# A change to a kernel

A Trainium2 kernel in raw Bass. Each change is traced through the code before it is run; then its result is given, and at the end why.

## The inputs

From the reference program:

~~~python
kernel_name = 'mk_adaln_d1_jaxref_r8_ed7e6e'
~~~

The reference program's inputs, by name, type and shape:

~~~text
L0_attn_x: float32 [16, 512, 128]
L0_attn_norm_g: float32 [128]
L0_attn_norm_b: float32 [128]
L0_attn_f_Win: float32 [512, 128]
L0_attn_f_convw: float32 [256, 1, 4]
L0_attn_f_convb: float32 [256]
L0_attn_f_Wx: float32 [40, 256]
L0_attn_f_Wdt: float32 [256, 8]
L0_attn_f_bdt: float32 [256]
L0_attn_f_Alog: float32 [256, 16]
L0_attn_f_D: float32 [256]
L0_attn_f_Wout: float32 [128, 256]
L0_attn_b_Win: float32 [512, 128]
L0_attn_b_convw: float32 [256, 1, 4]
L0_attn_b_convb: float32 [256]
L0_attn_b_Wx: float32 [40, 256]
L0_attn_b_Wdt: float32 [256, 8]
L0_attn_b_bdt: float32 [256]
L0_attn_b_Alog: float32 [256, 16]
L0_attn_b_D: float32 [256]
L0_attn_b_Wout: float32 [128, 256]
L0_ffn_gate_w: float32 [128, 8]
L0_ffn_ew1: float32 [8, 128, 256]
L0_ffn_ew2: float32 [8, 128, 256]
L0_ffn_ew3: float32 [8, 256, 128]
L0_ffn_sw1: float32 [128, 256]
L0_ffn_sw2: float32 [128, 256]
L0_ffn_sw3: float32 [256, 128]
L0_c: float32 [16, 128]
L0_wmod: float32 [128, 768]
~~~

## The kernel

This version passes the check below. Parts that the changes do not touch are left out, as marked.

~~~python
import concourse.bass as bass
from concourse import mybir
from contextlib import ExitStack
NB, T, D = 16, 512, 128
P = 128
NT = T // P
E = 2 * D
NH = E // P
N = 16
R = 8
TAPS = 4
NX = 8
NE = NX + 1
HID = 2 * D
EPS = 1e-5
STEPS = 2 * N
PAD = TAPS - 1
KINDS = 6
XN = 0
U, DTR, BCP, DT, Z, VT = 0, 2, 3, 4, 6, 8
PREP = 10
POSTF = 1 + 2 * PREP
PIECES = POSTF + NH
POSTB, PROJ, H2T, GATE, DOWN = 0, 2, 3, 4, 5
PREP_SLOT = (20, 4)
U_AT, DTR_AT, DT_AT, Z_AT, V_AT, VT_AT = 0, 3, 4, 6, 7, 8
LN_SLOT, XN_SLOT, RES_SLOT = 14, 19, 19
POST_F_SLOT = 17
POSTB_SLOT, PROJ_SLOT, FX_SLOT, LN3_SLOT, H2T_SLOT, GATE_SLOT = 1, 4, 5, 6, 8, 9
UP_SLOT, DOWN_SLOT = 9, 13
def piece(d, kind, half=0):
    return 1 + PREP * d + kind + half
def up_at(slot):
    k = slot - UP_SLOT
    return k if 0 <= k < 2 * NE else None
def down_at(slot):
    e, odd = divmod(slot - DOWN_SLOT, 2)
    return e if 0 <= e < NE and not odd else None
ORDER = [NX] + list(range(NX))
def adaln_mamba_moe(nc, t, out):
    f32, u32 = mybir.dt.float32, mybir.dt.uint32
    ALU, ACT = mybir.AluOpType, mybir.ActivationFunctionType
    ctx = ExitStack()
    with ctx:
        def sb(name, shape, dt=f32):
            return ctx.enter_context(nc.sbuf_tensor(name, shape, dt))
        def ps(name, shape):
            return ctx.enter_context(nc.psum_tensor(name, shape, f32))
        def sem(name):
            return ctx.enter_context(nc.semaphore(name))
        ident = sb("ident", [P, P])
# ... lines 52 to 59 left out
        wcT = [sb(f"wcT{d}", [D, NH, TAPS, P]) for d in range(2)]
        wzT = [sb(f"wzT{d}", [D, NH, P]) for d in range(2)]
        wxT = [sb(f"wxT{d}", [P, NH, R + 2 * N]) for d in range(2)]
        wdtT = [sb(f"wdtT{d}", [R, NH, P]) for d in range(2)]
# ... lines 64 to 88 left out
        th = sb("th", [P, 2, T])
        u = [sb(f"u{d}", [P, NH, T]) for d in range(2)]
        zs = [sb(f"zs{d}", [P, NH, T]) for d in range(2)]
        dtr = sb("dtr", [R, T])
        bc = [sb(f"bc{d}", [P, NT, 2 * N]) for d in range(2)]
        xb = sb("xb", [P, NH, T])
        ab = sb("ab", [P, NH, T])
        dt_ = [sb(f"dt{d}", [P, NH, T]) for d in range(2)]
        v = xb
        vT = [sb(f"vT{d}", [P, NT, E]) for d in range(2)]
        bt = sb("bt", [P, 2, NT, E])
        a = [sb(f"a{d}", [P, 2, NH, T]) for d in range(2)]
        h = sb("h", [P, 2, NH, T])
        acc = [sb(f"acc{d}", [P, NT, E]) for d in range(2)]
        def part(buf, rows, lo, shape):
            flat = buf.rearrange("p a b c -> p (a b c)") if len(buf.shape) == 4 else buf.rearrange("p a b -> p (a b)")
            size = 1
            for k in shape:
                size *= k
            flat = flat[0:rows, lo:lo + size]
            if len(shape) == 1:
                return flat
            if len(shape) == 2:
                return flat.rearrange("p (a b) -> p a b", b=shape[1])
            return flat.rearrange("p (a b c) -> p a b c", b=shape[1], c=shape[2])
        win_tap = [part(bt[:, :, :, :], P, d * NH * TAPS * D, [NH, TAPS, D]) for d in range(2)]
# ... lines 115 to 144 left out
        act = sb("act", [P, 2, 2, T])
        facc = sb("facc", [P, NT, D])
        osb = sb("osb", [P, NT, D])
        psB = ps("psB", [P, NH * T])
        psH = ps("psH", [P, NT * E])
        psP = ps("psP", [P, T])
        F0 = ps("F0", [P, T])
        F1 = ps("F1", [P, T])
        F2 = ps("F2", [P, T])
        mod_dram = nc.dram_tensor("mod_table", (NB, KINDS * D), f32, kind="Internal").ap()
        loaded = sem("loaded")
        const_ok = sem("const_ok")
        ident_ok = sem("ident_ok")
        taps_ok = sem("taps_ok")
        wt_tr = sem("wt_tr")
        wt_ev = sem("wt_ev")
# ... lines 161 to 173 left out
        pP_full = sem("pP_full")
        pP_free = sem("pP_free")
        th_s = sem("th_s")
        silu_s = sem("silu_s")
        sp_s = sem("sp_s")
        dt_s = sem("dt_s")
        v_s = sem("v_s")
        bt_s = sem("bt_s")
        pB_full = sem("pB_full")
        a_s = sem("a_s")
        h_s = sem("h_s")
        pH_full = sem("pH_full")
# ... lines 186 to 207 left out
        GATES = 13
        GATE_D = 6
        LOADS = 16 * 29
        MOD_STEPS = 12
        CONSTS = 8
        block = ctx.enter_context(nc.Block())
        def wait(eng, s, value):
            if not (isinstance(value, int) and value <= 0):
                eng.wait_ge(s, value)
        def passes(eng, body):
            body(0, True, False, False)
            body(1, True, True, False)
            with eng.Fori(2, NB - 1) as b:
                body(b, True, True, False)
            body(NB - 1, True, True, True)
            body(NB, False, True, True)
        @block.sync
        def _(sp):
# ... lines 226 to 257 left out
            def load(b):
                wait(sp, rN_s, 2 * b)
                sp.dma_start(x[:, :, :], t["x"][bass.ds(b, 1)].rearrange("a (k p) d -> p (a k) d", p=P))\
                    .then_inc(x_in, 16)
                row = mod_dram[bass.ds(b, 1), 0:3 * D].broadcast_to([P, 3 * D])
                sp.dma_start(modA[:, :, :].rearrange("p k d -> p (k d)"), row).then_inc(modA_in, 16)
            load(0)
            def body(b, scan, ffn, last):
                if ffn:
                    fb = b - 1
                    wait(sp, o_s, 2 * fb)
                    row = mod_dram[bass.ds(fb, 1), 2 * D:6 * D].broadcast_to([P, 4 * D])
                    sp.dma_start(modF[:, :, :].rearrange("p k d -> p (k d)"), row).then_inc(modF_in, 16)
                if scan and not last:
                    load(b + 1)
                if ffn:
                    sp.wait_ge(o_s, 2 * fb + 2)
                    sp.dma_start(out[bass.ds(fb, 1)].rearrange("a (k p) d -> p (a k) d", p=P), osb[:, :, :])\
                        .then_inc(out_d, 16)
            passes(sp, body)
            sp.wait_ge(out_d, 16 * NB)
        @block.gpsimd
        def _(pool):
# ... lines 281 to 285 left out
            g.iota(iota8[:, :], pattern=[[1, NX]], base=0, channel_multiplier=0,
                   allow_small_or_imprecise_dtypes=True).then_inc(const_ok, 1)
            g.memset(mhalf[:, :], -0.5).then_inc(const_ok, 1)
            def over_tiles(row):
                return row.unsqueeze(1).broadcast_to([P, NT, D])
            def bmul(step, d, n):
                wait(pool, pB_full, step - 1)
                if n == 0:
                    wait(pool, pP_free, PIECES * bmul.b + piece(d, VT, 1) + 1)
                g.tensor_tensor(bt[:, n % 2, :, :], vT[d][:, :, :],
                                bc[d][:, :, n:n + 1].broadcast_to([P, NT, E]), ALU.mult).then_inc(bt_s, 1)
            def rsqrt(dst, src):
                return g.tensor_tensor(dst, src, mhalf[:, :], ALU.pow)
            def norms(b, slot):
                if slot == LN_SLOT:
                    if isinstance(b, int) and b == 0:
                        pool.wait_ge(const_ok, CONSTS)
                    pool.wait_ge(lnA, 20 * b + 10)
                    rsqrt(rstd[:, :], stat[:, :, 3]).then_inc(rstdA, 1)
                if slot == LN_SLOT + 2:
                    pool.wait_ge(zA, 8 * b + 4)
                    pool.wait_ge(modA_in, 16 * b + 16)
                    wait(pool, pP_full, PIECES * (b - 1) + XN + 1)
                    g.tensor_tensor(xn[:, :, :], z1[:, :, :], over_tiles(modA[:, 1, :]), ALU.mult).then_inc(h1_s, 1)
                    pool.wait_ge(h1_s, 2 * b + 1)
                    g.tensor_tensor(z1[:, :, :], xn[:, :, :], over_tiles(modA[:, 0, :]), ALU.add).then_inc(h1_s, 1)
                if slot == LN_SLOT + 3:
                    pool.wait_ge(lnA, 20 * b + 20)
                    rsqrt(rstd[:, :], stat[:, :, 3]).then_inc(rstdA, 1)
                if slot == RES_SLOT:
                    wait(pool, rC_s, b)
                    g.tensor_tensor(rN[:, :, :], z1[:, :, :], over_tiles(modA[:, 2, :]), ALU.mult).then_inc(rN_s, 1)
                    pool.wait_ge(rN_s, 2 * b + 1)
                    pool.wait_ge(x_in, 16 * b + 16)
                    g.tensor_tensor(rN[:, :, :], rN[:, :, :], x[:, :, :], ALU.add).then_inc(rN_s, 1)
            def make_v(b, d):
                pool.wait_ge(dt_s, 2 * b + d + 1)
                wait(pool, pP_full, PIECES * (b - 1) + piece(1, VT, 1) + 1 if d == 0
                     else PIECES * b + piece(0, VT, 1) + 1)
                g.tensor_tensor(v[:, :, :], u[d][:, :, :], dt_[d][:, :, :], ALU.mult).then_inc(v_s, 1)
            def gate_y(b, d, half):
                if d == 0:
                    pool.wait_ge(pP_free, PIECES * b + POSTF + half + 1)
                    wait(pool, F2_full, (DOWN + NE) * (b - 1) + PROJ + 1)
                else:
                    pool.wait_ge(F2_free, (DOWN + 1) * b + POSTB + half + 1)
                g.tensor_tensor(yg[d][:, half, :], yt[d][:, :], zs[d][:, half, :], ALU.mult).then_inc(yg_s[d], 1)
            def ffn_side(fb, slot):
                if slot - POSTB_SLOT in (1, 2):
                    gate_y(fb, 1, slot - POSTB_SLOT - 1)
                if slot == FX_SLOT:
                    pool.wait_ge(F2_free, (DOWN + 1) * fb + PROJ + 1)
                    pool.wait_ge(rC_s, fb + 1)
                    wait(pool, o_s, 2 * fb)
                    g.tensor_tensor(x2[:, :, :], fx[:, :, :], rC[:, :, :], ALU.add).then_inc(x2_s, 1)
                if slot == LN3_SLOT:
                    pool.wait_ge(lnF, 10 * fb + 10)
                    rsqrt(rstdF[:, :], statF[:, :, 3]).then_inc(rstdF_s, 1)
                if slot == LN3_SLOT + 1:
                    pool.wait_ge(zF_s, NT * fb + NT)
                    g.tensor_tensor(fx[:, :, :], zF[:, :, :], over_tiles(modF[:, 2, :]), ALU.mult).then_inc(h2_s, 1)
                    pool.wait_ge(h2_s, 2 * fb + 1)
                    g.tensor_tensor(zF[:, :, :], fx[:, :, :], over_tiles(modF[:, 1, :]), ALU.add).then_inc(h2_s, 1)
                k = up_at(slot - 2)
                if k is not None:
                    at = 2 * NE * fb + k
                    pool.wait_ge(pf_s, at + 1)
                    pool.wait_ge(F1_free, at + 1)
                    wait(pool, F2_full, (DOWN + NE) * fb + DOWN + k // 2 - 1 if k >= 4 else (DOWN + NE) * fb)
                    g.tensor_tensor(act[:, k // 2 % 2, k % 2, :], pf[:, k % 2, :], gf[:, k % 3, :], ALU.mult)\
                        .then_inc(act_s, 1)
                if slot == STEPS - 1:
                    pool.wait_ge(facc_s, NX * NT * fb + NX * NT)
                    g.tensor_tensor(fx[:, :, :], facc[:, :, :], over_tiles(modF[:, 3, :]), ALU.mult).then_inc(o_s, 1)
                    pool.wait_ge(o_s, 2 * fb + 1)
                    wait(pool, out_d, 16 * fb)
                    g.tensor_tensor(osb[:, :, :], fx[:, :, :], x2[:, :, :], ALU.add).then_inc(o_s, 1)
            def side(b, slot, prep_b, prep_f, post_f):
                if post_f and slot - POST_F_SLOT in (1, 2):
                    gate_y(b, 0, slot - POST_F_SLOT - 1)
                if prep_f is not None:
                    norms(prep_f, slot)
                    if slot == PREP_SLOT[0] + V_AT:
                        make_v(prep_f, 0)
                if prep_b and slot == PREP_SLOT[1] + V_AT:
                    make_v(b, 1)
            for slot in range(STEPS):
                side(-1, slot, False, 0, False)
            bmul.b = 0
            bmul(0, 0, 0)
            def body(b, scan, ffn, last):
                for slot in range(STEPS):
                    if scan:
                        nxt = slot + 1
                        if nxt < STEPS:
                            bmul.b = b
                            bmul(STEPS * b + nxt, nxt // N, nxt % N)
                        elif not last:
                            bmul.b = b + 1
                            bmul(STEPS * b + nxt, 0, 0)
                    if scan:
                        side(b, slot, True, None if last else b + 1, True)
                    if ffn:
                        ffn_side(b - 1, slot)
            passes(pool, body)
        @block.scalar
        def _(act_e):
# ... lines 393 to 398 left out
            for d in range(2):
                s.activation(aneg[d][:, :, :], aneg[d][:, :, :], ACT.Copy, scale=-1.0).then_inc(halved, 1)
                s.activation(convb[d][:, :], convb[d][:, :], ACT.Copy, scale=0.5).then_inc(halved, 1)
            s.activation(w3[:, :, :, :], w3[:, :, :, :], ACT.Copy, scale=0.5).then_inc(halved, 1)
            for d in range(2):
                act_e.wait_ge(wt_tr, d + 1)
                s.activation(wcT[d][:, :, :, :], psB[:, 0:NH * TAPS * P], ACT.Copy).then_inc(wt_ev, 1)
                s.activation(wzT[d][:, :, :], psH[:, 0:NH * P], ACT.Copy).then_inc(wt_ev, 1)
                s.activation(wxT[d][:, :, :], psH[:, 2 * P:4 * P].rearrange("p (k c) -> p k c", c=P)[:, :, 0:R + 2 * N],
                             ACT.Copy).then_inc(wt_ev, 1)
                s.activation(wdtT[d][:, :, :], psH[0:R, 4 * P:6 * P], ACT.Copy).then_inc(wt_ev, 1)
                s.activation(woutT[d][:, :, :], psH[:, 6 * P:8 * P], ACT.Copy).then_inc(wt_ev, 1)
            act_e.wait_ge(c_step, 3)
            s.activation(cT[:, :], F0[:, 0:NB], ACT.Copy).then_inc(c_step, 1)
            act_e.wait_ge(halved, 7)
            def exps(step, b, d, n):
                wait(act_e, h_s, step - 1)
                if n == 0:
                    act_e.wait_ge(dt_s, 2 * b + d + 1)
                lo, hi = (1, T) if d == 0 else (0, T - 1)
                for half in range(NH):
                    s.activation(a[d][:, n % 2, half, lo:hi], dt_[d][:, half, lo:hi], ACT.Exp,
                                 scale=aneg[d][:, half, n:n + 1]).then_inc(a_s, 1)
            def take(b, pos):
                act_e.wait_ge(pP_full, PIECES * b + pos + 1)
            def silu(b, d, kind, half):
                k = 8 * b + 4 * d + (0 if kind == U else 2) + half
                take(b, piece(d, kind, half))
                wait(act_e, silu_s, k - 1)
                if kind == U:
                    s.activation(xh[:, half, :], psP[:, :], ACT.Identity, scale=0.5,
                                 bias=convb[d][:, half:half + 1]).then_inc(pP_free, 1)
                else:
                    s.activation(xh[:, half, :], psP[:, :], ACT.Copy, scale=0.5).then_inc(pP_free, 1)
                act_e.wait_ge(pP_free, PIECES * b + piece(d, kind, half) + 1)
                s.activation(th[:, half, :], xh[:, half, :], ACT.Tanh).then_inc(th_s, 1)
            def prep(b, d, k):
                if k - U_AT in (0, 1):
                    silu(b, d, U, k - U_AT)
                if k == DTR_AT:
                    take(b, piece(d, DTR))
                    s.activation(dtr[:, :], psP[0:R, :], ACT.Copy).then_inc(pP_free, 1)
                    take(b, piece(d, BCP))
                    s.activation(bc[d][:, :, :], psP[:, 0:NT * 2 * N], ACT.Copy).then_inc(pP_free, 1)
                if k - DT_AT in (0, 1):
                    half = k - DT_AT
                    q = 5 * (2 * b + d)
                    take(b, piece(d, DT, half))
                    wait(act_e, dt_s, 2 * b + d)
                    wait(act_e, pP_free, PIECES * b + piece(0, VT, 1) + 1 if d else PIECES * (b - 1) + piece(1, VT, 1) + 1)
                    s.activation(xb[:, half, :], psP[:, :], ACT.Identity,
                                 bias=bdt[d][:, half:half + 1]).then_inc(pP_free, 1)
                    act_e.wait_ge(pP_free, PIECES * b + piece(d, DT, half) + 1)
                    s.activation(ab[:, half, :], xb[:, half, :], ACT.Abs).then_inc(sp_s, 1)
                    act_e.wait_ge(sp_s, q + 2 * half + 1)
                    s.activation(ab[:, half, :], ab[:, half, :], ACT.Exp, scale=-1.0).then_inc(sp_s, 1)
                    if half == 1:
                        act_e.wait_ge(sp_s, q + 4)
                        s.activation(ab[:, :, :], ab[:, :, :], ACT.Ln, bias=1.0).then_inc(sp_s, 1)
                if k - VT_AT in (0, 1):
                    half = k - VT_AT
                    take(b, piece(d, VT, half))
                    s.activation(vT[d][:, :, half * P:half * P + P], psP[:, :].rearrange("p (k c) -> p k c", c=P),
                                 ACT.Copy).then_inc(pP_free, 1)
                if k - Z_AT in (0, 1):
                    silu(b, d, Z, k - Z_AT)
            def side(b, slot, prep_b, prep_f):
                if prep_f is not None:
                    if slot == XN_SLOT:
                        take(prep_f, XN)
                        s.activation(xnT[:, PAD:PAD + T], psP[:, :], ACT.Identity, scale=norm[:, 0:1],
                                     bias=norm[:, 1:2]).then_inc(pP_free, 1)
                    prep(prep_f, 0, slot - PREP_SLOT[0])
                if prep_b:
                    prep(b, 1, slot - PREP_SLOT[1])
            def ffn_side(fb, slot):
                if slot == H2T_SLOT:
                    act_e.wait_ge(F2_full, (DOWN + NE) * fb + H2T + 1)
                    s.activation(h2T[:, :], F2[:, :], ACT.Copy).then_inc(F2_free, 1)
                if slot == GATE_SLOT + 2:
                    act_e.wait_ge(gate_s, GATES * fb + GATE_D)
                    s.activation(ge[:, :], gd[:, :], ACT.Exp).then_inc(ge_s, 1)
                k = up_at(slot)
                if k is not None:
                    at = 2 * NE * fb + k
                    act_e.wait_ge(F0_full, at + 1)
                    wait(act_e, pf_s, at - 1)
                    s.activation(tf[:, k % 2, :], F0[:, :], ACT.Tanh, scale=0.5).then_inc(F0_free, 1)
                    s.activation(hf[:, k % 2, :], F0[:, :], ACT.Copy).then_inc(F0_free, 1)
                    act_e.wait_ge(F1_full, at + 1)
                    wait(act_e, act_s, at - 2)
                    s.activation(gf[:, k % 3, :], F1[:, :], ACT.Copy).then_inc(F1_free, 1)
                if down_at(slot) == 0:
                    act_e.wait_ge(F2_full, (DOWN + NE) * fb + DOWN + 1)
                    wait(act_e, o_s, 2 * fb)
                    s.activation(facc[:, :, :], F2[:, :], ACT.Copy).then_inc(F2_free, 1)
# ... lines 495 to 498 left out
            def body(b, scan, ffn, last):
                for slot in range(STEPS):
                    nxt = slot + 1
                    if scan and nxt < STEPS:
                        exps(STEPS * b + nxt, b, nxt // N, nxt % N)
                    elif scan and not last:
                        exps(STEPS * b + nxt, b + 1, 0, 0)
                    if scan:
                        if slot == FX_SLOT + 2:
                            wait(act_e, x2_s, b)
                            act_e.wait_ge(rN_s, 2 * b + 2)
                            s.activation(rC[:, :, :], rN[:, :, :], ACT.Copy).then_inc(rC_s, 1)
                        side(b, slot, True, None if last else b + 1)
                    if ffn:
                        ffn_side(b - 1, slot)
            passes(act_e, body)
        @block.vector
        def _(dve):
            w = nc.vector
            w.memset(xnT[:, 0:PAD], 0.0).then_inc(const_ok, 1)
            w.memset(xnT[:, PAD + T:], 0.0).then_inc(const_ok, 1)
            for ring in range(2):
                w.memset(a[0][:, ring, :, 0:1], 0.0).then_inc(const_ok, 1)
                w.memset(a[1][:, ring, :, T - 1:T], 0.0).then_inc(const_ok, 1)
            dve.wait_ge(loaded, LOADS)
            for d in range(2):
                for half in range(NH):
                    for j in range(TAPS):
                        w.tensor_scalar(win_tap[d][:, half, j, :], win_nat[d][:, half, :],
                                        convw[d][:, half, j:j + 1], None, ALU.mult).then_inc(taps_ok, 1)
            dve.wait_ge(c_step, 1)
            w.scalar_tensor_tensor(c_silu[:, :], c_th[:, :], 1.0, c_nat[:, :], ALU.add, ALU.mult).then_inc(c_step, 1)
# ... lines 531 to 540 left out
            w.tensor_scalar(gabs[:, :, :], gabs[:, :, :], 0.25, None, ALU.max).then_inc(mod_v, 1)
            w.tensor_scalar(gsgn[:, :, :], gsgn[:, :, :], -1.0, None, ALU.add).then_inc(mod_v, 1)
            dve.wait_ge(mod_v, KINDS + 4)
            for k in range(2):
                w.tensor_tensor(mod[:, 2 + 3 * k, :], gsgn[:, k, :], gabs[:, k, :], ALU.mult).then_inc(mod_v, 1)
            dve.wait_ge(mod_v, MOD_STEPS)
            def scan(step, d, n):
                dve.wait_ge(pB_full, step + 1)
                dve.wait_ge(a_s, NH * (step + 1))
                wait(dve, pH_full, step - 1)
                order = slice(None) if d == 0 else slice(None, None, -1)
                w.tensor_tensor_scan(h[:, n % 2, :, :].rearrange("p k t -> p (k t)")[:, order],
                                     a[d][:, n % 2, :, :].rearrange("p k t -> p (k t)")[:, order],
                                     psB[:, order], 0.0, ALU.mult, ALU.add).then_inc(h_s, 1)
            def read_out(step, d, n, b):
                dve.wait_ge(pH_full, step + 1)
                wait(dve, acc_s, NT * step)
                if n == 0:
                    if d == 0:
                        wait(dve, pP_full, PIECES * (b - 1) + POSTF + NH)
                    else:
                        wait(dve, F2_full, (DOWN + NE) * (b - 1) + POSTB + NH)
                for i in range(NT):
                    dst, src = acc[d][:, i, :], psH[:, i * E:i * E + E]
                    c = bc[d][:, i, N + n:N + n + 1]
                    if n == 0:
                        w.tensor_scalar(dst, src, c, None, ALU.mult).then_inc(acc_s, 1)
                    else:
                        w.scalar_tensor_tensor(dst, src, c, dst, ALU.mult, ALU.add).then_inc(acc_s, 1)
            def statistics(x_, st_, stat_, sig, q):
                for i in range(NT):
# ... lines 572 to 583 left out
            def normalize(dst, x_, stat_, rstd_, sig):
                for i in range(NT):
                    w.tensor_scalar(dst[:, i, :], x_[:, i, :], stat_[:, i, 2:3], rstd_[:, i:i + 1],
                                    ALU.subtract, ALU.mult).then_inc(sig, 1)
            def norms(b, slot):
                if slot == LN_SLOT:
                    dve.wait_ge(x_in, 16 * b + 16)
                    wait(dve, zA, 8 * b)
                    statistics(x, st, stat, lnA, 20 * b)
                if slot == LN_SLOT + 1:
                    dve.wait_ge(rstdA, 2 * b + 1)
                    wait(dve, rN_s, 2 * b)
                    normalize(z1, x, stat, rstd, zA)
                if slot == LN_SLOT + 3:
                    dve.wait_ge(h1_s, 2 * b + 2)
                    dve.wait_ge(zA, 8 * b + 4)
                    statistics(z1, st, stat, lnA, 20 * b + 10)
                if slot == LN_SLOT + 4:
                    dve.wait_ge(rstdA, 2 * b + 2)
                    normalize(xn, z1, stat, rstd, zA)
            def silu(b, d, kind, half):
                k = 8 * b + 4 * d + (0 if kind == U else 2) + half
                dve.wait_ge(th_s, k + 1)
                wait(dve, yg_s[d], NH * b)
                dst = (u if kind == U else zs)[d][:, half, :]
                w.scalar_tensor_tensor(dst, th[:, half, :], 1.0, xh[:, half, :], ALU.add, ALU.mult).then_inc(silu_s, 1)
            def prep(b, d, k):
                if k - U_AT in (1, 2):
                    silu(b, d, U, k - U_AT - 1)
                if k == DT_AT + 2:
                    dve.wait_ge(sp_s, 5 * (2 * b + d) + 5)
                    w.scalar_tensor_tensor(dt_[d][:, :, :], xb[:, :, :], 0.0, ab[:, :, :], ALU.max, ALU.add)\
                        .then_inc(dt_s, 1)
                if k - Z_AT in (1, 2):
                    silu(b, d, Z, k - Z_AT - 1)
            def skip_add(b, d, half):
                if d == 0:
                    dve.wait_ge(pP_full, PIECES * b + POSTF + half + 1)
                    src, sig = psP, pP_free
                else:
                    dve.wait_ge(F2_full, (DOWN + NE) * b + POSTB + half + 1)
                    src, sig = F2, F2_free
                wait(dve, yg_s[d], NH * b + half)
                w.scalar_tensor_tensor(yt[d][:, :], u[d][:, half, :], skip[d][:, half:half + 1], src[:, :],
                                       ALU.mult, ALU.add).then_inc(sig, 1)
# ... lines 629 to 701 left out
            def side(b, slot, prep_b, prep_f, post_f):
                if post_f and slot in (POST_F_SLOT, POST_F_SLOT + 1):
                    skip_add(b, 0, slot - POST_F_SLOT)
                if prep_f is not None:
                    norms(prep_f, slot)
                    prep(prep_f, 0, slot - PREP_SLOT[0])
                if prep_b:
                    prep(b, 1, slot - PREP_SLOT[1])
            for slot in range(STEPS):
                side(-1, slot, False, 0, False)
            dve.wait_ge(const_ok, CONSTS)
            def body(b, scan_, ffn, last):
                for slot in range(STEPS):
                    step = STEPS * b + slot
                    if scan_:
                        scan(step, slot // N, slot % N)
                    if slot > 0 and scan_:
                        read_out(step - 1, (slot - 1) // N, (slot - 1) % N, b)
                    elif slot == 0 and ffn:
                        read_out(step - 1, 1, N - 1, b - 1)
                    if scan_:
                        side(b, slot, True, None if last else b + 1, True)
                    if ffn:
                        ffn_side(b - 1, slot)
            passes(dve, body)
        @block.tensor
        def _(pe):
# ... lines 729 to 731 left out
            for d in range(2):
                pe.wait_ge(taps_ok, NH * TAPS * (d + 1))
                if d:
                    pe.wait_ge(wt_ev, 5)
                for half in range(NH):
                    for j in range(TAPS):
                        col = (half * TAPS + j) * P
                        m.transpose(psB[:, col:col + P], win_tap[d][:, half, j, :], ident[:, :])
                    m.transpose(psH[:, half * P:half * P + P], win_nat[d][:, NH + half, :], ident[:, :])
                    k = R + 2 * N
                    m.transpose(psH[:, (2 + half) * P:(2 + half) * P + k], wx_nat[d][:, half * P:half * P + P],
# ... lines 743 to 750 left out
            m.matmul(F0[0:NB, :], cT[:, :], wmod[:, 0:T], start=True, stop=True)
            m.matmul(F1[0:NB, 0:2 * D], cT[:, :], wmod[:, T:KINDS * D], start=True, stop=True).then_inc(mod_mm, 1)
            pe.wait_ge(mod_v, KINDS)
            pe.wait_ge(wt_ev, 10)
            pe.wait_ge(halved, 7)
            def tr_b(step, n):
                pe.wait_ge(bt_s, step + 1)
                wait(pe, h_s, step)
                for half in range(NH):
                    for i in range(NT):
                        last = m.transpose(psB[:, half * T + i * P:half * T + i * P + P],
                                           bt[:, n % 2, i, half * P:half * P + P], ident[:, :])
                last.then_inc(pB_full, 1)
            def tr_h(step, n):
                pe.wait_ge(h_s, step + 1)
                wait(pe, acc_s, NT * step)
                for i in range(NT):
                    for half in range(NH):
                        last = m.transpose(psH[:, i * E + half * P:i * E + half * P + P],
                                           h[:, n % 2, half, i * P:i * P + P], ident[:, :])
                last.then_inc(pH_full, 1)
            def prep(b, d, k):
                def open_piece(kind, half=0):
                    wait(pe, pP_free, PIECES * b + piece(d, kind, half))
                if k - U_AT in (0, 1):
                    k -= U_AT
                    open_piece(U, k)
                    for j in range(TAPS):
                        lo = j if d == 0 else 2 * PAD - j
                        last = m.matmul(psP[:, :], wcT[d][:, k, j, :], xnT[:, lo:lo + T],
                                        start=(j == 0), stop=(j == TAPS - 1))
                    last.then_inc(pP_full, 1)
                    return
                if k == DTR_AT:
                    pe.wait_ge(silu_s, 8 * b + 4 * d + 2)
                    open_piece(DTR)
                    for half in range(NH):
                        last = m.matmul(psP[0:R, :], wxT[d][:, half, 0:R], u[d][:, half, :],
                                        start=(half == 0), stop=(half == NH - 1))
                    last.then_inc(pP_full, 1)
                    open_piece(BCP)
                    for i in range(NT):
                        for half in range(NH):
                            last = m.matmul(psP[:, i * 2 * N:(i + 1) * 2 * N], u[d][:, half, i * P:i * P + P],
                                            wxT[d][:, half, R:R + 2 * N], start=(half == 0), stop=(half == NH - 1))
                    last.then_inc(pP_full, 1)
                if k - DT_AT in (0, 1):
                    open_piece(DT, k - DT_AT)
                    m.matmul(psP[:, :], wdtT[d][:, k - DT_AT, :], dtr[:, :], start=True, stop=True).then_inc(pP_full, 1)
                if k - VT_AT in (0, 1):
                    pe.wait_ge(v_s, 2 * b + d + 1)
                    open_piece(VT, k - VT_AT)
                    for i in range(NT):
                        last = m.transpose(psP[:, i * P:i * P + P], v[:, k - VT_AT, i * P:i * P + P], ident[:, :])
                    last.then_inc(pP_full, 1)
                if k - Z_AT in (0, 1):
                    open_piece(Z, k - Z_AT)
                    m.matmul(psP[:, :], wzT[d][:, k - Z_AT, :], xnT[:, PAD:PAD + T], start=True, stop=True)\
                        .then_inc(pP_full, 1)
            def side(b, slot, prep_b, prep_f, post_f):
                if post_f and slot in (POST_F_SLOT, POST_F_SLOT + 1):
                    half = slot - POST_F_SLOT
                    pe.wait_ge(acc_s, NT * (STEPS * b + N))
                    wait(pe, pP_free, PIECES * b + POSTF + half)
                    for i in range(NT):
                        last = m.transpose(psP[:, i * P:i * P + P], acc[0][:, i, half * P:half * P + P], ident[:, :])
                    last.then_inc(pP_full, 1)
                if prep_f is not None:
                    if slot == XN_SLOT:
                        pe.wait_ge(zA, 8 * prep_f + 8)
                        wait(pe, pP_free, PIECES * prep_f)
                        for i in range(NT):
                            last = m.transpose(psP[:, i * P:i * P + P], xn[:, i, :], ident[:, :])
                        last.then_inc(pP_full, 1)
                    prep(prep_f, 0, slot - PREP_SLOT[0])
                if prep_b:
                    prep(b, 1, slot - PREP_SLOT[1])
            def ffn_side(fb, slot):
                free = (DOWN + 1) * fb
                if slot - POSTB_SLOT in (0, 1):
                    half = slot - POSTB_SLOT
                    if half == 0:
                        pe.wait_ge(acc_s, NT * (STEPS * fb + STEPS))
                        wait(pe, facc_s, NX * NT * fb)
                    else:
                        pe.wait_ge(F2_free, free + POSTB + half)
                    for i in range(NT):
                        last = m.transpose(F2[:, i * P:i * P + P], acc[1][:, i, half * P:half * P + P], ident[:, :])
                    last.then_inc(F2_full, 1)
                k = up_at(slot)
                if k is not None:
                    x_, half = ORDER[k // 2], k % 2
                    at = 2 * NE * fb + k
                    if k == 0:
                        pe.wait_ge(F2_free, free + H2T + 1)
                    wait(pe, F0_free, 2 * at)
                    m.matmul(F0[:, :], w1[:, x_, half * P:half * P + P], h2T[:, :], start=True, stop=True)\
                        .then_inc(F0_full, 1)
                    wait(pe, F1_free, at)
                    m.matmul(F1[:, :], w2[:, x_, half * P:half * P + P], h2T[:, :], start=True, stop=True)\
                        .then_inc(F1_full, 1)
# ... lines 852 to 888 left out
            def body(b, scan_, ffn, last):
                for slot in range(STEPS):
                    step = STEPS * b + slot
                    if scan_:
                        tr_b(step, slot % N)
                    if ffn:
                        ffn_side(b - 1, slot)
                    if (slot > 0 and scan_) or (slot == 0 and ffn):
                        tr_h(step - 1, (slot - 1) % N)
                    if ffn:
                        ffn_late(b - 1, slot)
                    if scan_:
                        side(b, slot, True, None if last else b + 1, True)
            passes(pe, body)
_NAMES = {
# ... lines 904 to 907 left out
_DIR = ["Win", "convw", "convb", "Wx", "Wdt", "bdt", "Alog", "D", "Wout"]
def kernel(**inputs):
# ... lines 910 to 915 left out
    def given(name):
        arr = _np.ascontiguousarray(inputs[name])
        arrays[f"in_{name}"] = arr
        return nc.dram_tensor(f"in_{name}", arr.shape, _mybir.dt.from_np(arr.dtype), kind="ExternalInput").ap()
# ... lines 920 to 922 left out
    out = nc.dram_tensor("out_x", (NB, T, D), _mybir.dt.float32, kind="ExternalOutput").ap()
# ... lines 924 to 927 left out
~~~

## The check

Each version is built for the chip and then run in the instruction-level simulator with its race detector on. The run must end, and the outputs must be finite and agree with the reference within bounds. A version can fail by a data race, a semaphore race, a deadlock, NaN or inf, wrong values, a read of memory that it has not written, or a refusal by the build. The simulator fills memory that was never written with NaN and refuses most reads of bytes that still belong to an earlier tile. The race detector takes semaphore waits and drains, with what follows from them, as order. Queue order serves between TensorE's matmuls and transposes, except in the row-tile case below; on another engine it does not order a compute instruction's write after an earlier compute instruction's read, whatever the distance. It also counts as data races, when nothing orders them, two engines on one PSUM bank and 32-partition quadrant, reads included; two matmuls from different row tiles of one tiling mode into one bank and quadrant; and two Pool instructions in which different Q7 cores both read or both write the same 16 partitions, the cores being counted from each operand's start partition. A wait on an engine's compute instruction covers its earlier compute instructions. Most reads of SBUF or PSUM bytes last written under another tensor's name are refused, padding included.

## Change 1, to the kernel above

~~~diff
--- before.py
+++ after.py
@@ -17,13 +17,13 @@
 PAD = TAPS - 1
 KINDS = 6
 XN = 0
-U, DTR, BCP, DT, Z, VT = 0, 2, 3, 4, 6, 8
-PREP = 10
+U, XD, CP, DT, Z = 0, 2, 3, 4, 6
+PREP = 8
 POSTF = 1 + 2 * PREP
 PIECES = POSTF + NH
 POSTB, PROJ, H2T, GATE, DOWN = 0, 2, 3, 4, 5
 PREP_SLOT = (20, 4)
-U_AT, DTR_AT, DT_AT, Z_AT, V_AT, VT_AT = 0, 3, 4, 6, 7, 8
+U_AT, XD_AT, DT_AT, Z_AT, V_AT = 0, 3, 4, 6, 7
 LN_SLOT, XN_SLOT, RES_SLOT = 14, 19, 19
 POST_F_SLOT = 17
 POSTB_SLOT, PROJ_SLOT, FX_SLOT, LN3_SLOT, H2T_SLOT, GATE_SLOT = 1, 4, 5, 6, 8, 9
@@ -89,15 +89,15 @@
         th = sb("th", [P, 2, T])
         u = [sb(f"u{d}", [P, NH, T]) for d in range(2)]
         zs = [sb(f"zs{d}", [P, NH, T]) for d in range(2)]
-        dtr = sb("dtr", [R, T])
-        bc = [sb(f"bc{d}", [P, NT, 2 * N]) for d in range(2)]
+        xd = sb("xd", [R + N, T])
+        cc = [sb(f"cc{d}", [P, NT, N]) for d in range(2)]
         xb = sb("xb", [P, NH, T])
         ab = sb("ab", [P, NH, T])
         dt_ = [sb(f"dt{d}", [P, NH, T]) for d in range(2)]
-        v = xb
-        vT = [sb(f"vT{d}", [P, NT, E]) for d in range(2)]
-        bt = sb("bt", [P, 2, NT, E])
-        a = [sb(f"a{d}", [P, 2, NH, T]) for d in range(2)]
+        v = [sb(f"v{d}", [P, NH, T]) for d in range(2)]
+        bb = sb("bb", [P, 2, 2, T])
+        bt = sb("bt", [P, 2, NH, T])
+        zero = sb("zero", [P, NH, 1])
         h = sb("h", [P, 2, NH, T])
         acc = [sb(f"acc{d}", [P, NT, E]) for d in range(2)]
         def part(buf, rows, lo, shape):
@@ -145,12 +145,13 @@
         act = sb("act", [P, 2, 2, T])
         facc = sb("facc", [P, NT, D])
         osb = sb("osb", [P, NT, D])
-        psB = ps("psB", [P, NH * T])
+        psA = ps("psA", [P, NH * T])
         psH = ps("psH", [P, NT * E])
         psP = ps("psP", [P, T])
         F0 = ps("F0", [P, T])
         F1 = ps("F1", [P, T])
         F2 = ps("F2", [P, T])
+        b_dram = nc.dram_tensor("b_rows", (2, N, T), f32, kind="Internal").ap()
         mod_dram = nc.dram_tensor("mod_table", (NB, KINDS * D), f32, kind="Internal").ap()
         loaded = sem("loaded")
         const_ok = sem("const_ok")
@@ -178,8 +179,9 @@
         sp_s = sem("sp_s")
         dt_s = sem("dt_s")
         v_s = sem("v_s")
+        brow_out = sem("brow_out")
+        bb_in = sem("bb_in")
         bt_s = sem("bt_s")
-        pB_full = sem("pB_full")
         a_s = sem("a_s")
         h_s = sem("h_s")
         pH_full = sem("pH_full")
@@ -209,7 +211,7 @@
         GATE_D = 6
         LOADS = 16 * 29
         MOD_STEPS = 12
-        CONSTS = 8
+        CONSTS = 5
         block = ctx.enter_context(nc.Block())
         def wait(eng, s, value):
             if not (isinstance(value, int) and value <= 0):
@@ -261,8 +263,38 @@
                     .then_inc(x_in, 16)
                 row = mod_dram[bass.ds(b, 1), 0:3 * D].broadcast_to([P, 3 * D])
                 sp.dma_start(modA[:, :, :].rearrange("p k d -> p (k d)"), row).then_inc(modA_in, 16)
+            def rows_out(b, d):
+                sp.wait_ge(pP_free, PIECES * b + piece(d, XD) + 1)
+                sp.dma_start(b_dram[d], xd[R:R + N, :]).then_inc(brow_out, 16)
+            def rows_in(b, d, pair):
+                step = STEPS * b + N * d + 2 * pair
+                if pair == 0:
+                    sp.wait_ge(brow_out, 16 * (2 * b + d + 1))
+                wait(sp, bt_s, step - 2)
+                src = b_dram[d, 2 * pair:2 * pair + 2, :].rearrange("n t -> (n t)").unsqueeze(0)
+                sp.dma_start(bb[:, pair % 2, :, :].rearrange("p n t -> p (n t)"), src.broadcast_to([P, 2 * T]))\
+                    .then_inc(bb_in, 16)
             load(0)
+            rows_out(0, 0)
+            rows_in(0, 0, 0)
+            rows_in(0, 0, 1)
             def body(b, scan, ffn, last):
+                for slot in range(STEPS):
+                    if scan and slot == PREP_SLOT[1] + XD_AT + 1:
+                        rows_out(b, 1)
+                    if scan and not last and slot == PREP_SLOT[0] + XD_AT + 1:
+                        rows_out(b + 1, 0)
+                    if slot % 2 == 0:
+                        step = slot + 4
+                        if scan and step < STEPS:
+                            rows_in(b, step // N, step % N // 2)
+                        elif scan and not last:
+                            rows_in(b + 1, 0, (step - STEPS) // 2)
+                    if slot == 0:
+                        early(b, scan, ffn, last)
+                    if slot == STEPS - 1:
+                        late(b, scan, ffn, last)
+            def early(b, scan, ffn, last):
                 if ffn:
                     fb = b - 1
                     wait(sp, o_s, 2 * fb)
@@ -270,7 +302,9 @@
                     sp.dma_start(modF[:, :, :].rearrange("p k d -> p (k d)"), row).then_inc(modF_in, 16)
                 if scan and not last:
                     load(b + 1)
+            def late(b, scan, ffn, last):
                 if ffn:
+                    fb = b - 1
                     sp.wait_ge(o_s, 2 * fb + 2)
                     sp.dma_start(out[bass.ds(fb, 1)].rearrange("a (k p) d -> p (a k) d", p=P), osb[:, :, :])\
                         .then_inc(out_d, 16)
@@ -289,11 +323,14 @@
             def over_tiles(row):
                 return row.unsqueeze(1).broadcast_to([P, NT, D])
             def bmul(step, d, n):
-                wait(pool, pB_full, step - 1)
+                wait(pool, h_s, step - 1)
                 if n == 0:
-                    wait(pool, pP_free, PIECES * bmul.b + piece(d, VT, 1) + 1)
-                g.tensor_tensor(bt[:, n % 2, :, :], vT[d][:, :, :],
-                                bc[d][:, :, n:n + 1].broadcast_to([P, NT, E]), ALU.mult).then_inc(bt_s, 1)
+                    pool.wait_ge(v_s, bmul.unit)
+                if n % 2 == 0:
+                    pool.wait_ge(bb_in, 8 * (step + 2))
+                g.tensor_tensor(bt[:, n % 2, :, :], v[d][:, :, :],
+                                bb[:, n // 2 % 2, n % 2, :].unsqueeze(1).broadcast_to([P, NH, T]),
+                                ALU.mult).then_inc(bt_s, 1)
             def rsqrt(dst, src):
                 return g.tensor_tensor(dst, src, mhalf[:, :], ALU.pow)
             def norms(b, slot):
@@ -320,9 +357,8 @@
                     g.tensor_tensor(rN[:, :, :], rN[:, :, :], x[:, :, :], ALU.add).then_inc(rN_s, 1)
             def make_v(b, d):
                 pool.wait_ge(dt_s, 2 * b + d + 1)
-                wait(pool, pP_full, PIECES * (b - 1) + piece(1, VT, 1) + 1 if d == 0
-                     else PIECES * b + piece(0, VT, 1) + 1)
-                g.tensor_tensor(v[:, :, :], u[d][:, :, :], dt_[d][:, :, :], ALU.mult).then_inc(v_s, 1)
+                wait(pool, bt_s, STEPS * (b - 1) + N * (d + 1))
+                g.tensor_tensor(v[d][:, :, :], u[d][:, :, :], dt_[d][:, :, :], ALU.mult).then_inc(v_s, 1)
             def gate_y(b, d, half):
                 if d == 0:
                     pool.wait_ge(pP_free, PIECES * b + POSTF + half + 1)
@@ -371,17 +407,17 @@
                     make_v(b, 1)
             for slot in range(STEPS):
                 side(-1, slot, False, 0, False)
-            bmul.b = 0
+            bmul.unit = 1
             bmul(0, 0, 0)
             def body(b, scan, ffn, last):
                 for slot in range(STEPS):
                     if scan:
                         nxt = slot + 1
                         if nxt < STEPS:
-                            bmul.b = b
+                            bmul.unit = 2 * b + 1 + nxt // N
                             bmul(STEPS * b + nxt, nxt // N, nxt % N)
                         elif not last:
-                            bmul.b = b + 1
+                            bmul.unit = 2 * b + 3
                             bmul(STEPS * b + nxt, 0, 0)
                     if scan:
                         side(b, slot, True, None if last else b + 1, True)
@@ -402,7 +438,7 @@
             s.activation(w3[:, :, :, :], w3[:, :, :, :], ACT.Copy, scale=0.5).then_inc(halved, 1)
             for d in range(2):
                 act_e.wait_ge(wt_tr, d + 1)
-                s.activation(wcT[d][:, :, :, :], psB[:, 0:NH * TAPS * P], ACT.Copy).then_inc(wt_ev, 1)
+                s.activation(wcT[d][:, :, :, :], psA[:, 0:NH * TAPS * P], ACT.Copy).then_inc(wt_ev, 1)
                 s.activation(wzT[d][:, :, :], psH[:, 0:NH * P], ACT.Copy).then_inc(wt_ev, 1)
                 s.activation(wxT[d][:, :, :], psH[:, 2 * P:4 * P].rearrange("p (k c) -> p k c", c=P)[:, :, 0:R + 2 * N],
                              ACT.Copy).then_inc(wt_ev, 1)
@@ -412,12 +448,14 @@
             s.activation(cT[:, :], F0[:, 0:NB], ACT.Copy).then_inc(c_step, 1)
             act_e.wait_ge(halved, 7)
             def exps(step, b, d, n):
-                wait(act_e, h_s, step - 1)
+                wait(act_e, h_s, step)
+                lo, hi, first = (1, T, 0) if d == 0 else (0, T - 1, T - 1)
+                decay = psA[:, :].rearrange("p (k t) -> p k t", t=T)
                 if n == 0:
                     act_e.wait_ge(dt_s, 2 * b + d + 1)
-                lo, hi = (1, T) if d == 0 else (0, T - 1)
+                    s.activation(decay[:, :, first:first + 1], zero[:, :, :], ACT.Copy).then_inc(a_s, 1)
                 for half in range(NH):
-                    s.activation(a[d][:, n % 2, half, lo:hi], dt_[d][:, half, lo:hi], ACT.Exp,
+                    s.activation(decay[:, half, lo:hi], dt_[d][:, half, lo:hi], ACT.Exp,
                                  scale=aneg[d][:, half, n:n + 1]).then_inc(a_s, 1)
             def take(b, pos):
                 act_e.wait_ge(pP_full, PIECES * b + pos + 1)
@@ -435,17 +473,17 @@
             def prep(b, d, k):
                 if k - U_AT in (0, 1):
                     silu(b, d, U, k - U_AT)
-                if k == DTR_AT:
-                    take(b, piece(d, DTR))
-                    s.activation(dtr[:, :], psP[0:R, :], ACT.Copy).then_inc(pP_free, 1)
-                    take(b, piece(d, BCP))
-                    s.activation(bc[d][:, :, :], psP[:, 0:NT * 2 * N], ACT.Copy).then_inc(pP_free, 1)
+                if k == XD_AT:
+                    take(b, piece(d, XD))
+                    wait(act_e, brow_out, 16 * (2 * b + d))
+                    s.activation(xd[:, :], psP[0:R + N, :], ACT.Copy).then_inc(pP_free, 1)
+                    take(b, piece(d, CP))
+                    s.activation(cc[d][:, :, :], psP[:, 0:NT * N], ACT.Copy).then_inc(pP_free, 1)
                 if k - DT_AT in (0, 1):
                     half = k - DT_AT
                     q = 5 * (2 * b + d)
                     take(b, piece(d, DT, half))
                     wait(act_e, dt_s, 2 * b + d)
-                    wait(act_e, pP_free, PIECES * b + piece(0, VT, 1) + 1 if d else PIECES * (b - 1) + piece(1, VT, 1) + 1)
                     s.activation(xb[:, half, :], psP[:, :], ACT.Identity,
                                  bias=bdt[d][:, half:half + 1]).then_inc(pP_free, 1)
                     act_e.wait_ge(pP_free, PIECES * b + piece(d, DT, half) + 1)
@@ -455,11 +493,6 @@
                     if half == 1:
                         act_e.wait_ge(sp_s, q + 4)
                         s.activation(ab[:, :, :], ab[:, :, :], ACT.Ln, bias=1.0).then_inc(sp_s, 1)
-                if k - VT_AT in (0, 1):
-                    half = k - VT_AT
-                    take(b, piece(d, VT, half))
-                    s.activation(vT[d][:, :, half * P:half * P + P], psP[:, :].rearrange("p (k c) -> p k c", c=P),
-                                 ACT.Copy).then_inc(pP_free, 1)
                 if k - Z_AT in (0, 1):
                     silu(b, d, Z, k - Z_AT)
             def side(b, slot, prep_b, prep_f):
@@ -517,9 +550,7 @@
             w = nc.vector
             w.memset(xnT[:, 0:PAD], 0.0).then_inc(const_ok, 1)
             w.memset(xnT[:, PAD + T:], 0.0).then_inc(const_ok, 1)
-            for ring in range(2):
-                w.memset(a[0][:, ring, :, 0:1], 0.0).then_inc(const_ok, 1)
-                w.memset(a[1][:, ring, :, T - 1:T], 0.0).then_inc(const_ok, 1)
+            w.memset(zero[:, :, :], 0.0).then_inc(const_ok, 1)
             dve.wait_ge(loaded, LOADS)
             for d in range(2):
                 for half in range(NH):
@@ -544,14 +575,14 @@
             for k in range(2):
                 w.tensor_tensor(mod[:, 2 + 3 * k, :], gsgn[:, k, :], gabs[:, k, :], ALU.mult).then_inc(mod_v, 1)
             dve.wait_ge(mod_v, MOD_STEPS)
-            def scan(step, d, n):
-                dve.wait_ge(pB_full, step + 1)
-                dve.wait_ge(a_s, NH * (step + 1))
+            def scan(step, d, n, unit):
+                dve.wait_ge(a_s, NH * (step + 1) + unit)
+                dve.wait_ge(bt_s, step + 1)
                 wait(dve, pH_full, step - 1)
                 order = slice(None) if d == 0 else slice(None, None, -1)
-                w.tensor_tensor_scan(h[:, n % 2, :, :].rearrange("p k t -> p (k t)")[:, order],
-                                     a[d][:, n % 2, :, :].rearrange("p k t -> p (k t)")[:, order],
-                                     psB[:, order], 0.0, ALU.mult, ALU.add).then_inc(h_s, 1)
+                w.tensor_tensor_scan(h[:, n % 2, :, :].rearrange("p k t -> p (k t)")[:, order], psA[:, order],
+                                     bt[:, n % 2, :, :].rearrange("p k t -> p (k t)")[:, order],
+                                     0.0, ALU.mult, ALU.add).then_inc(h_s, 1)
             def read_out(step, d, n, b):
                 dve.wait_ge(pH_full, step + 1)
                 wait(dve, acc_s, NT * step)
@@ -562,7 +593,7 @@
                         wait(dve, F2_full, (DOWN + NE) * (b - 1) + POSTB + NH)
                 for i in range(NT):
                     dst, src = acc[d][:, i, :], psH[:, i * E:i * E + E]
-                    c = bc[d][:, i, N + n:N + n + 1]
+                    c = cc[d][:, i, n:n + 1]
                     if n == 0:
                         w.tensor_scalar(dst, src, c, None, ALU.mult).then_inc(acc_s, 1)
                     else:
@@ -714,7 +745,7 @@
                 for slot in range(STEPS):
                     step = STEPS * b + slot
                     if scan_:
-                        scan(step, slot // N, slot % N)
+                        scan(step, slot // N, slot % N, 2 * b + 1 + slot // N)
                     if slot > 0 and scan_:
                         read_out(step - 1, (slot - 1) // N, (slot - 1) % N, b)
                     elif slot == 0 and ffn:
@@ -736,7 +767,7 @@
                 for half in range(NH):
                     for j in range(TAPS):
                         col = (half * TAPS + j) * P
-                        m.transpose(psB[:, col:col + P], win_tap[d][:, half, j, :], ident[:, :])
+                        m.transpose(psA[:, col:col + P], win_tap[d][:, half, j, :], ident[:, :])
                     m.transpose(psH[:, half * P:half * P + P], win_nat[d][:, NH + half, :], ident[:, :])
                     k = R + 2 * N
                     m.transpose(psH[:, (2 + half) * P:(2 + half) * P + k], wx_nat[d][:, half * P:half * P + P],
@@ -753,14 +784,6 @@
             pe.wait_ge(mod_v, KINDS)
             pe.wait_ge(wt_ev, 10)
             pe.wait_ge(halved, 7)
-            def tr_b(step, n):
-                pe.wait_ge(bt_s, step + 1)
-                wait(pe, h_s, step)
-                for half in range(NH):
-                    for i in range(NT):
-                        last = m.transpose(psB[:, half * T + i * P:half * T + i * P + P],
-                                           bt[:, n % 2, i, half * P:half * P + P], ident[:, :])
-                last.then_inc(pB_full, 1)
             def tr_h(step, n):
                 pe.wait_ge(h_s, step + 1)
                 wait(pe, acc_s, NT * step)
@@ -781,28 +804,22 @@
                                         start=(j == 0), stop=(j == TAPS - 1))
                     last.then_inc(pP_full, 1)
                     return
-                if k == DTR_AT:
+                if k == XD_AT:
                     pe.wait_ge(silu_s, 8 * b + 4 * d + 2)
-                    open_piece(DTR)
+                    open_piece(XD)
                     for half in range(NH):
-                        last = m.matmul(psP[0:R, :], wxT[d][:, half, 0:R], u[d][:, half, :],
+                        last = m.matmul(psP[0:R + N, :], wxT[d][:, half, 0:R + N], u[d][:, half, :],
                                         start=(half == 0), stop=(half == NH - 1))
                     last.then_inc(pP_full, 1)
-                    open_piece(BCP)
+                    open_piece(CP)
                     for i in range(NT):
                         for half in range(NH):
-                            last = m.matmul(psP[:, i * 2 * N:(i + 1) * 2 * N], u[d][:, half, i * P:i * P + P],
-                                            wxT[d][:, half, R:R + 2 * N], start=(half == 0), stop=(half == NH - 1))
+                            last = m.matmul(psP[:, i * N:(i + 1) * N], u[d][:, half, i * P:i * P + P],
+                                            wxT[d][:, half, R + N:R + 2 * N], start=(half == 0), stop=(half == NH - 1))
                     last.then_inc(pP_full, 1)
                 if k - DT_AT in (0, 1):
                     open_piece(DT, k - DT_AT)
-                    m.matmul(psP[:, :], wdtT[d][:, k - DT_AT, :], dtr[:, :], start=True, stop=True).then_inc(pP_full, 1)
-                if k - VT_AT in (0, 1):
-                    pe.wait_ge(v_s, 2 * b + d + 1)
-                    open_piece(VT, k - VT_AT)
-                    for i in range(NT):
-                        last = m.transpose(psP[:, i * P:i * P + P], v[:, k - VT_AT, i * P:i * P + P], ident[:, :])
-                    last.then_inc(pP_full, 1)
+                    m.matmul(psP[:, :], wdtT[d][:, k - DT_AT, :], xd[0:R, :], start=True, stop=True).then_inc(pP_full, 1)
                 if k - Z_AT in (0, 1):
                     open_piece(Z, k - Z_AT)
                     m.matmul(psP[:, :], wzT[d][:, k - Z_AT, :], xnT[:, PAD:PAD + T], start=True, stop=True)\
@@ -889,8 +906,6 @@
             def body(b, scan_, ffn, last):
                 for slot in range(STEPS):
                     step = STEPS * b + slot
-                    if scan_:
-                        tr_b(step, slot % N)
                     if ffn:
                         ffn_side(b - 1, slot)
                     if (slot > 0 and scan_) or (slot == 0 and ffn):
~~~

### Trace

1. Hunks in order, with no judgement yet.
 - Constants: pieces become U, XD, CP, DT, Z. `PREP` 10→8, so `POSTF`=17 and `PIECES`=19.
 - SBUF: `dtr`, `bc`, `vT`, `a` go. `xd`, `cc`, `bb`, `zero` arrive, `v` gets its own pair, and `bt` is reshaped.
 - PSUM `psB` is renamed `psA` (two banks); DRAM `b_rows` is new.
 - Semaphores: `brow_out` and `bb_in` are added, `pB_full` goes; `CONSTS` 8→5.
 - SP: `rows_out`, `rows_in`, and a slot loop with `early` and `late`.
 - Pool: `bmul` multiplies `v` by `bb`; `make_v` has a new wait.
 - ACT: `exps` writes decay into `psA`; XD and CP evacuations; VT removed.
 - DVE: `zero` memset; the scan takes `psA` and `bt`; `read_out` uses `cc`.
 - PE: `tr_b` and VT go; XD and CP matmuls.

2. Do the piece numbers match the issue order? For d=0: XN 0, U 1–2, XD 3, CP 4, DT 5–6, Z 7–8. For d=1: 9–16. POSTF is 17–18 and the next XN is 19. PE issues `prep(b,1)` in slots 4–11, POSTF in 17–18, XN in 19 and `prep(b+1,0)` in 20–27. The orders agree. `rows_out(0,0)` waits for `pP_free` 4: XN, two U evacuations, then the `xd` copy. That increment is the write of `xd`. `CONSTS`: iota, `mhalf`, two pads and `zero` make 5.

3. Are the new operands legal? The scan reads `psA` (PSUM) and `bt` (SBUF), so only one tensor comes from PSUM. Pool touches only `v`, `bb` and `bt`, all SBUF. ACT writes fp32 into PSUM. The XD matmul has 24 output rows, and `xd[R:R + N]` is a [16, 512] DMA source matching `b_dram[d]`. The CP groups share a bank but each closes before the next opens. Growth is 8 KiB for `v`, 8 for `bb`, under 3 for `xd` and `cc`; 25 KiB per partition leaves with `a`, `vT` and `bc`, so space shrinks.

4. Can `exps` overwrite decay still in use? `wait(act_e, h_s, step)` requires scan step-1 to be complete, and scan is the only reader of `psA`. At n=0, `dt_s` also puts the `zero` memset before ACT's read, because that memset is earlier on DVE. At step 0 the same wait follows the preamble: PE begins `prep` only after `wt_ev` 10. The count `NH * (step + 1) + unit` has unit 1 at step 0, so 3 (one edge write, two exps); at step 16 unit 2 gives 36, which is 34 for the exps and 2 for the edges. At d=1 column T-1 receives the zero and columns 0 to T-2 are rewritten. The scan gets whole data.

5. Do the removed waits leave an overwrite open? `xb` waits on `dt_s` at 2b+d, which is the last DVE read, and `v` no longer aliases it. `v[d]` waits for all 16 products through `bt_s >= 32(b-1)+16(d+1)`. `bt[n % 2]` waits on `h_s` step-1, which covers scan step-2. `cc[1]` for block b+1 is rewritten at slot 7, after an exps wait on `h_s` that covers the slot-0 `read_out` on DVE. `dt_` is rewritten after its exps and `make_v`, through the `a_s` and `bt_s` waits in the scan. `xd` is guarded by `brow_out` for the DMA and by `pP_full` for the PE reads.

6. Can SP deadlock? `rows_out(b,1)` sits at slot 8 and `rows_in(b,1,0)` at slot 12; `rows_out(b+1,0)` is at 24 and its first `rows_in` at 28. `late` waits for `o_s`, produced in Pool's slot 31. By then the rows for the next steps 0–3 have been requested, and the next request at slot 0 serves step 4, which Pool reaches only afterwards. On the final pass no further rows are asked for. No cycle appears.

7. Is the DRAM round trip ordered? `rows_in` with pair 0 waits for `brow_out` 16·(2b+d+1). Only one `rows_out` can be outstanding, because ACT waits for `brow_out` before rewriting `xd` and SP waits for that rewrite. The count therefore identifies one transfer. Overwriting `b_dram[d]` follows the previous block's products, by way of `h_s` and ACT.

8. Does `bb_in` identify its transfer in the same way? The producers are `rows_in(0, 0, 0)` and `rows_in(0, 0, 1)`, issued one after the other. Pair 0 waits for `brow_out`; for pair 1 step is 2, so `wait(sp, bt_s, step - 2)` has value 0 and is skipped. Both DMAs are in flight and both do `.then_inc(bb_in, 16)`. The consumer at step 0 does `pool.wait_ge(bb_in, 8 * (step + 2))`, which is 16. Pool's `bt_s` is still 0, and nothing orders DMA 1's increments after that wait.

9. Could queue order on SP make the first 16 belong to pair 0? The Trainium skill, in its DMA page, says completion is not FIFO per issuing engine. It adds that two DMAs in flight sharing one semaphore let a later DMA's early engine completions satisfy the earlier one's threshold, and it prescribes one semaphore per in-flight slot. Here increments from pair 1 can make up the 16, and `bb[:, 0]` may be unfinished when Pool reads it.

10. Is it only a start-up effect? The middle trip at SP slot 0 calls `rows_in` for step 4, pair 2. It waits for `bt_s` 2, meaning pair 0 is consumed. Pair 1 may still be in flight; Pool's step-2 wait is `bb_in` 32. Pairs 1 and 2 can both contribute to reaching 32. In general SP waits for `bt_s` at step-2, while the wait for the preceding pair comes just after that. Two pairs therefore remain outstanding through every unit, until the last pair, where the total is exact.

11. Does the ring depth save it? `bb` has two slots, and reuse of a slot is correct: pair 2 rewrites slot 0 only after `bt_s` 2. That protects bytes from being overwritten, not the meaning of the count. Of the other streams, `x_in` and `modA_in` have each new load wait on an event after the previous arrival was consumed, so only one is outstanding.

12. Parts of `ffn_late`, `ffn_side`, `statistics` and `kernel` are left out; nothing above depends on them. Values, spaces, operands and engine-to-engine orders close on the printed lines. The remaining fault is the `bb_in` wait, present from the first `bmul`, which increments of two unordered DMAs can meet. The expected result is a semaphore race reported at that wait; the doubt is whether the detector takes DMAs of one queue as ordered.

Verdict before the run: it fails with a semaphore race (chance of passing: 17 in 100).

### Result

The version failed with a semaphore race.

~~~text
SemaphoreRace: Pool (I-375) waits for semaphore $127 bb_in >= 16, which can be met by SP (I-89) (incremented it to 16) and also by SP (I-90) (incremented it to 32): on hardware the wait may pass after either.
~~~

## Trying a fix

Step 8 found this fault: SP I-89 and I-90 are the two prologue `rows_in` calls, and either can feed Pool I-375's `bb_in >= 16`. Arrivals need one semaphore per `bb` slot, where the existing `bt_s` wait already holds back that slot's next transfer.

~~~diff
--- before.py
+++ after.py
@@ -181,5 +181,5 @@
         v_s = sem("v_s")
         brow_out = sem("brow_out")
-        bb_in = sem("bb_in")
+        bb_in = [sem(f"bb_in{i}") for i in range(2)]
         bt_s = sem("bt_s")
         a_s = sem("a_s")
@@ -274,5 +274,5 @@
                 src = b_dram[d, 2 * pair:2 * pair + 2, :].rearrange("n t -> (n t)").unsqueeze(0)
                 sp.dma_start(bb[:, pair % 2, :, :].rearrange("p n t -> p (n t)"), src.broadcast_to([P, 2 * T]))\
-                    .then_inc(bb_in, 16)
+                    .then_inc(bb_in[pair % 2], 16)
             load(0)
             rows_out(0, 0)
@@ -328,5 +328,5 @@
                     pool.wait_ge(v_s, bmul.unit)
                 if n % 2 == 0:
-                    pool.wait_ge(bb_in, 8 * (step + 2))
+                    pool.wait_ge(bb_in[n // 2 % 2], 4 * (step + 4 - n % 4))
                 g.tensor_tensor(bt[:, n % 2, :, :], v[d][:, :, :],
                                 bb[:, n // 2 % 2, n % 2, :].unsqueeze(1).broadcast_to([P, NH, T]),
~~~

Each unit has eight pairs, so slot parity carries across units. Pool's waits at steps 0, 2, 4 and 6 become 16, 16, 32 and 32 on alternating semaphores, exact for each arrival. A slot's next DMA follows `bt_s` at step-2, hence after Pool's wait on that slot. One more semaphore is used and no memory. The main risk is a second fault hidden by the first, likely in left-out lines; the printed orders otherwise close. Chance of passing: 83 in 100.

The patched version passed the check.

The run confirms that waits of 16, 16, 32 and 32 on alternating semaphores hold under the check, and no second fault showed; the patched version was not run on a chip. It cures the fault: the increment itself now says which slot has landed. Two row loads may still overlap, and nothing of the change is given up. The forecast's "likely in left-out lines" was a guess, which the run did not bear out.

## Why change 1 failed

For a wait for at least a count, an uncounted increment that could make up the count in place of a counted one is harmless only if ordered after the wait or after the counted ones; the Trainium skill's DMA page denies completion order per issuing engine. Before the change `bmul` read `bc` and `vT`, written by ACT, with no DMA between. A chip would be exposed too: the page reports partly stale data on trn2 from this pattern. This kernel on a chip: not run.

The trace in hindsight. The forecast was right, by the right cause. Steps 8 and 9 decided it; step 10 showed that it persists past the start. Step 4 says of scan that it "is the only reader of `psA`". That is false: ACT's preamble also reads it into `wcT`. The step's conclusion stands, because the first `exps` waits for `dt_s`, which follows PE work done after `wt_ev` 10. Step 10 speaks of a middle trip, but its `bt_s` 2 and `bb_in` 32 are block 0's, the first trip; in block b they are 32b + 2 and 256b + 32, and the argument is the same. The result settles step 12's doubt: the detector does not take the increments of these two DMAs as ordered, although SP issued both. Steps 8 to 10 rest on printed lines; step 4's count of 3 at step 0 also needs ACT's first `exps` call, which is not printed and which step 12 does not list among the left-out parts. The patched version passed with the orders of steps 4 to 7 unchanged.

To carry over. When a change adds a DMA stream, count how many of its DMAs may be in flight at each wait; if two in flight share one semaphore, a threshold short of both does not say which has landed.
